# A change to a kernel

A Trainium2 kernel in Tile for eight cores. Each change is traced through the code before it is run; then its result is given, and at the end why.

## The inputs

From the reference program:

~~~python
kernel_name = 'mk_conv_attn_hybrid_d2_conv_nhwc256_r2_672dbb'
~~~

The reference program's inputs, by name, type and shape, before any split over the cores:

~~~text
x: bfloat16 [4, 32, 32, 128]
L0_conv_v_w: bfloat16 [128, 256]
L0_conv_v_b: bfloat16 [256]
L0_conv_qd_w: bfloat16 [128, 144]
L0_conv_qd_b: bfloat16 [144]
L0_conv_qs_w: bfloat16 [128, 72]
L0_conv_qw_w: bfloat16 [128, 72]
L0_conv_qw_b: bfloat16 [72]
L0_conv_out_w: bfloat16 [256, 128]
L0_conv_out_b: bfloat16 [128]
L0_conv_prior: bfloat16 [1, 1, 1, 1, 9, 2]
L0_conv_dscale: bfloat16 [1, 1, 1, 8, 1, 1]
L1_attn_W_x: bfloat16 [256, 128]
L1_attn_b_x: bfloat16 [256]
L1_attn_W_slice: bfloat16 [32, 32]
L1_attn_b_slice: bfloat16 [32]
L1_attn_W_temp: bfloat16 [1, 32]
L1_attn_b_temp: bfloat16 [1]
L1_attn_W_out: bfloat16 [128, 256]
L1_attn_b_out: bfloat16 [128]
L1_ffn_Wr: bfloat16 [128, 8]
L1_ffn_br: bfloat16 [8]
L1_ffn_ln_g: bfloat16 [8, 128]
L1_ffn_ln_b: bfloat16 [8, 128]
L1_ffn_W1: bfloat16 [8, 128, 512]
L1_ffn_b1: bfloat16 [8, 512]
L1_ffn_W2: bfloat16 [8, 512, 128]
L1_ffn_b2: bfloat16 [8, 128]
~~~

## The kernel

This version passes the check below. Parts that the changes do not touch are left out, as marked.

~~~python
import numpy as np
import ml_dtypes
import concourse.bass as bass
from concourse import mybir
F32 = mybir.dt.float32
BF = mybir.dt.bfloat16
F16 = mybir.dt.float16
U16 = mybir.dt.uint16
U32 = mybir.dt.uint32
A = mybir.AluOpType
AF = mybir.ActivationFunctionType
AX = mybir.AxisListType
TBL = 1 + 34 * 17
FRONT = 640
MAGIC = 12582912.0
LNL = float(np.log(-np.log(np.float32(1e-6))))
def input_shard_spec():
    return {"x": (("core_a", "core_b"), None, None, None)}
def _consts():
    ident = np.eye(128, dtype=np.float32)
    block = np.kron(np.eye(4), np.ones((32, 32))).astype(np.float32)
    gm = np.kron(np.eye(32), np.full((4, 4), 0.25)).astype(np.float32)
# ... lines 23 to 51 left out
class _Ordered:
    on = False
    def __init__(self, tc, eng):
        self._tc, self._eng, self._own = tc, eng, False
    def __getattr__(self, name):
        f = getattr(self._eng, name)
        if not (_Ordered.on or self._own) or name in ("partition_id", "snap"):
            return f
        def call(*a, **k):
            return self._tc.keep_in_program_order(f(*a, **k))
        return call
def kernel(tc, ins, outs):
    nc = tc.nc
    _Ordered.on = False
    V, S, T, Q = (_Ordered(tc, e) for e in (nc.vector, nc.scalar, nc.tensor, nc.sync))
    P = nc.gpsimd
# ... lines 68 to 75 left out
    with (
        tc.sbuf_pool(name="sb", bufs=1) as sb,
        tc.sbuf_pool(name="p2", bufs=1) as p2,
        tc.sbuf_pool(name="rot", bufs=2) as rot,
        tc.tile_pool(name="dr", bufs=1, space=bass.MemoryType.DRAM) as dr,
    ):
        p1_open = tc.sbuf_pool(name="p1", bufs=1)
        p1 = p1_open.__enter__()
# ... lines 84 to 86 left out
        K = tc.keep_in_program_order
        def bank(shape, dtype=F32):
            cnt[0] += 1
            return psp.tile(shape, dtype, name=f"pb{cnt[0]}", tag="pb")
# ... lines 91 to 96 left out
        xf = p1.tile([128, 8, 128], BF, name="xf")
        xo = sb.tile([128, 4, 128], BF, name="xo")
        cb = sb.tile([128, 400], BF, name="cb")
        c32 = sb.tile([128, 256], F32, name="c32")
        c16 = sb.tile([72, 72], F16, name="c16")
        tbl = p1.tile([72, 2, 512], F32, name="tbl")
        qdw = p1.tile([128, 144], BF, name="qdw")
        qsw = p1.tile([128, 72], BF, name="qsw")
        qww = p1.tile([128, 72], BF, name="qww")
        vw = p1.tile([128, 256], BF, name="vw")
        prs = p1.tile([9, 2], BF, name="prs")
        dsc = p1.tile([8, 1], BF, name="dsc")
        qb = p1.tile([72, 3], BF, name="qb")
        ows = sb.tile([128, 4, 128], BF, name="ows")
        vbr = p1.tile([8, 32], BF, name="vbr")
        w1 = p2.tile([128, 8, 512], BF, name="w1")
        w2 = sb.tile([128, 8, 4, 128], BF, name="w2")
# ... lines 114 to 121 left out
        P.dma_start(out=prs[:], in_=ins["L0_conv_prior"].rearrange("a b c d k t -> (a b c d k) t"))
        P.dma_start(out=dsc[:], in_=ins["L0_conv_dscale"].rearrange("a b c g d e -> (a b c g) (d e)"))
        P.dma_start(out=qb[:, 0:2], in_=ins["L0_conv_qd_b"].rearrange("(a b) -> a b", b=2))
        P.dma_start(out=qb[:, 2:3], in_=ins["L0_conv_qw_b"].rearrange("(a b) -> a b", b=1))
# ... lines 126 to 129 left out
        P.dma_start(out=vbr[:], in_=ins["L0_conv_v_b"].rearrange("(g c) -> g c", c=32))
        spr = p2.tile([128, 9, 128], BF, name="spr")
# ... lines 132 to 135 left out
        wxn = p2.tile([128, 2, 128], BF, name="wxn")
        nc.sync.dma_start(out=wxn[:], in_=ins["L1_attn_W_x"].rearrange("(a p) c -> p a c", p=128))
        won = p2.tile([128, 256], BF, name="won")
        nc.sync.dma_start(out=won[:], in_=ins["L1_attn_W_out"][:, :])
        wsn = p2.tile([32, 4, 32], BF, name="wsn")
# ... lines 141 to 143 left out
        bvr = p2.tile([4, 128], BF, name="bvr")
# ... lines 145 to 153 left out
        btB = p2.tile([128, 1], BF, name="btB")
        nc.sync.dma_start(out=btB[:], in_=ins["L1_attn_b_temp"][:].partition_broadcast(128))
        obr = sb.tile([1, 2, 128], BF, name="obr")
        nc.sync.dma_start(out=obr[:, 0], in_=ins["L0_conv_out_b"].rearrange("(o c) -> o c", o=1))
        nc.sync.dma_start(out=obr[:, 1], in_=ins["L1_attn_b_out"].rearrange("(o c) -> o c", o=1))
        bxB = p2.tile([128, 256], BF, name="bxB")
        nc.sync.dma_start(out=bxB[:], in_=ins["L1_attn_b_x"][:].partition_broadcast(128))
        wr = p2.tile([128, 8], BF, name="wr")
        nc.sync.dma_start(out=wr[:], in_=ins["L1_ffn_Wr"][:, :])
        brB = sb.tile([128, 8], BF, name="brB")
        nc.sync.dma_start(out=brB[:], in_=ins["L1_ffn_br"][:].partition_broadcast(128))
        fv = p2.tile([8, 2, 128], BF, name="fv")
        nc.sync.dma_start(out=fv[:, 0], in_=ins["L1_ffn_ln_g"][:, :])
        nc.sync.dma_start(out=fv[:, 1], in_=ins["L1_ffn_ln_b"][:, :])
        b1r = p2.tile([1, 8, 512], BF, name="b1r")
        nc.sync.dma_start(out=b1r[:], in_=ins["L1_ffn_b1"][:, :].unsqueeze(0))
        dh = p2.tile([128, 256], BF, name="dh")
        nc.sync.dma_start(out=dh[:], in_=dh_d[:, :])
        b2n = sb.tile([8, 128], BF, name="b2n")
        nc.sync.dma_start(out=b2n[:], in_=ins["L1_ffn_b2"][:, :])
        bxr = sb.tile([1, 256], BF, name="bxr")
        nc.sync.dma_start(out=bxr[:], in_=ins["L1_attn_b_x"].rearrange("(o c) -> o c", o=1))
        one = sb.tile([1, 128], BF, name="one")
        P.memset(one[:], 1.0)
        cns = sb.tile([128, 2], F32, name="cns")
        P.memset(cns[:, 0:1], 0.8)
        P.memset(cns[:, 1:2], 0.9)
        xe = p2.tile([128, 4, 128], F32, name="xe")
        xeb = p2.tile([128, 4, 128], BF, name="xeb")
        P.memset(xe[:, :, 127:128], 1.0)
# ... lines 184 to 189 left out
        mh = sb.tile([128, 4], F32, name="mh")
        P.memset(mh[:], -0.5)
        def rsqrt(out, var, eps):
            n = out.shape[-1]
            V.tensor_scalar(out=out, in0=var, scalar1=eps, scalar2=None, op0=A.add)
            P.tensor_tensor(out=out, in0=out, in1=mh[:, 0:n], op=A.pow)
        xT = bank([128, 1024], BF)
# ... lines 197 to 201 left out
        st = sb.tile([128, 2, 6], F32, name="st")
        for i in range(2):
            V.bn_stats(out=st[:, i], in_=xT[:, i * 512 : i * 512 + 512])
        mv = sb.tile([128, 2], F32, name="mv")
        V.bn_aggr(out=mv[:], in_=st[:])
        m2 = sb.tile([128, 2], F32, name="m2")
        V.tensor_copy(out=m2[:, 0:1], in_=mv[:, 0:1])
# ... lines 209 to 213 left out
        gs = sb.tile([128, 4], F32, name="gs")
        V.tensor_copy(out=gs[:, 0:2], in_=gp[:])
# ... lines 216 to 218 left out
        V.tensor_scalar(out=gs[:, 3:4], in0=gs[:, 2:3], scalar1=-1.0, scalar2=0.0, op0=A.mult, op1=A.max)
        rstd = sb.tile([128, 1], F32, name="rstd")
        rsqrt(rstd[:], gs[:, 3:4], 1e-5)
        nmr = sb.tile([128, 1], F32, name="nmr")
# ... lines 223 to 225 left out
        xno = p1.tile([128, 512], BF, name="xno")
        V.tensor_scalar(out=xno[:], in0=xoT[:], scalar1=rstd[:], scalar2=nmr[:], op0=A.mult, op1=A.add)
        xn = p1.tile([128, 1024], BF, name="xn")
        S.activation(out=xn[:], in_=xT[:], func=AF.Identity, scale=rstd[:], bias=nmr[:])
# ... lines 230 to 233 left out
        pvf = sb.tile([72, 4], F32, name="pvf")
        V.tensor_tensor(out=pvf[:, 0:2], in0=pvp[:, 0:2], in1=qb[:, 0:2], op=A.add)
        V.tensor_copy(out=pvf[:, 2:3], in_=pvp[:, 2:3])
        V.tensor_copy(out=pvf[:, 3:4], in_=qb[:, 2:3])
# ... lines 238 to 244 left out
        ft = lambda nm, dt=F32: p1.tile([72, 2, 256], dt, name=nm)
        sig, wgt = ft("sig"), ft("wgt", BF)
        for th in range(2):
# ... lines 248 to 250 left out
        for th in range(2):
# ... lines 252 to 260 left out
        vb = sb.tile([128, 4], F32, name="vb")
# ... lines 262 to 266 left out
        vt = sb.tile([128, FRONT + 4 * TBL, 2], BF, name="vt")
# ... lines 268 to 289 left out
        idt = p1.tile([72, 2, 16, 4, 16], F16, name="idt")
        wc = p1.tile([72, 2, 2, 256, 2], BF, name="wc")
        wdr = dr.tile([2, 8, 2, 9, 512], BF, name="wdr")
        w36 = p2.tile([128, 2, 512], BF, name="w36")
        P.memset(w36[:].rearrange("p a b -> p (a b)").bitcast(F32), 0.0)
        idx = sb.tile([128, 2, 4, 9, 16], U16, name="idx")
        w16 = lambda ap: ap.rearrange("p (h l) -> p h l", l=16)
        def prepare_a(th):
            h = lambda t_: t_[:, th]
            for pq, i, u, m in ((p_y, 1, uy, 6.0), (p_x, 0, ux, 3.0)):
                c = slice(th * 256, th * 256 + 256)
                V.scalar_tensor_tensor(
                    out=h(u), in0=pq[:, c], scalar=pvf[:, i : i + 1], in1=h(sig), op0=A.add, op1=A.mult
                )
                V.scalar_tensor_tensor(out=h(u), in0=h(u), scalar=m, in1=tbl[:, i, c], op0=A.mult, op1=A.add)
            V.tensor_scalar(out=h(uy), in0=h(uy), scalar1=0.0, scalar2=33.0, op0=A.max, op1=A.min)
            V.tensor_scalar(out=h(ux), in0=h(ux), scalar1=0.5, scalar2=17.0, op0=A.max, op1=A.min)
            V.tensor_scalar(out=h(fl), in0=h(uy), scalar1=-0.5, scalar2=MAGIC, op0=A.add, op1=A.add)
            V.tensor_scalar(out=h(ex), in0=h(ux), scalar1=MAGIC, scalar2=-MAGIC, op0=A.add, op1=A.add)
            V.tensor_scalar(out=h(ey), in0=h(fl), scalar1=-MAGIC, scalar2=0.0, op0=A.add, op1=A.max)
            V.tensor_tensor(out=h(dx), in0=h(ux), in1=h(ex), op=A.subtract)
            S.activation(out=h(ax), in_=h(dx), func=AF.Abs, scale=2.0)
        def send_weights(th):
            for cx in range(2):
                Q.dma_start(
                    out=w36[cx * 18 : cx * 18 + 18, th],
                    in_=wc[th * 54 : th * 54 + 18, th, cx].rearrange("p a b -> p (a b)"),
                )
            for cx in range(2):
                Q.dma_start(
                    out=wdr[th, :, cx].rearrange("g k n -> g k n"),
                    in_=wc[:, th, cx].rearrange("p a b -> p (a b)"),
                )
        def prepare_b(th):
            h = lambda t_: t_[:, th]
            V.tensor_scalar(out=h(ty), in0=h(ey), scalar1=17.0, scalar2=None, op0=A.mult)
            V.tensor_scalar(out=h(ty1), in0=h(ey), scalar1=17.0, scalar2=-1.0, op0=A.mult, op1=A.add)
            V.tensor_tensor(out=idt[:, th, :, 0], in0=w16(h(ex)), in1=w16(h(ty)), op=A.add)
            V.scalar_tensor_tensor(out=h(ox), in0=h(dx), scalar=0.0, in1=h(ex), op0=A.is_gt, op1=A.add)
            S.copy(out=idt[:, th, :, 1], in_=idt[:, th, :, 0])
            V.tensor_tensor(out=h(fy), in0=h(uy), in1=h(ey), op=A.subtract)
            V.tensor_tensor(out=idt[:, th, :, 2], in0=w16(h(ox)), in1=w16(h(ty1)), op=A.add)
            S.copy(out=idt[:, th, :, 3], in_=idt[:, th, :, 2])
            V.tensor_tensor(out=h(wj1), in0=h(fy), in1=h(wgt), op=A.mult)
            V.tensor_tensor(out=h(wj0), in0=h(wgt), in1=h(wj1), op=A.subtract)
            wjs = (wj0, wj1)
            for jj in (1, 0):
                V.tensor_tensor(out=wc[:, th, 1, :, jj], in0=h(ax), in1=h(wjs[jj]), op=A.mult)
            for jj in (1, 0):
                V.tensor_tensor(out=wc[:, th, 0, :, jj], in0=h(wjs[jj]), in1=wc[:, th, 1, :, jj], op=A.subtract)
            if th == 0:
                send_weights(0)
        def prepare_c(th):
            for h0 in (0, 8):
                ib = bank([128, 8, 4, 2, 9], F16)
                for q in range(8):
                    for gs in range(2):
                        T.transpose(
                            ib[gs * 64 : gs * 64 + 64, q].rearrange("p a b c -> p (a b c)"),
                            idt[:, th, h0 + q].rearrange("p a b -> p (a b)"),
                            c16[:],
                        )
                for gs in range(2):
                    pr = slice(gs * 64, gs * 64 + 64)
                    o_ = idx[pr, th, :, :, h0 : h0 + 8]
                    i_ = ib[pr, :, :, gs, :].rearrange("p h s k -> p s k h")
                    if gs or th:
                        S.copy(out=o_, in_=i_)
                    else:
                        V.tensor_copy(out=o_, in_=i_)
        wreps = {}
        def spread(th, s_):
            wreps[th, s_] = wrep = rot.tile([128, 9, 512], BF, name="wrep", bufs=5)
            if s_ == th * 3:
                return
            src = wdr[th, 2 * s_ : 2 * s_ + 2].rearrange("g c k n -> (g c) k n")
            for c in range(3):
                k3 = slice(c * 3, c * 3 + 3)
                Q.dma_start(out=wrep[:, k3], in_=src[:, k3].unsqueeze(1).to_broadcast([4, 32, 3, 512]))
        def spread_pe(th, k):
            wb = bank([128, 512])
            T.matmul(wb[:], lhsT=spr[:, k], rhs=w36[:, th], start=True, stop=True)
            S.copy(out=wreps[th, th * 3][:, k], in_=wb[:])
        prepare_a(0)
        prepare_b(0)
        prepare_c(0)
        for o_ in (Q, S, T, V):
            o_._own = True
        for s_ in range(3):
            spread(0, s_)
        wtl = p2.tile([128, 2, 32], BF, name="wtl")
        wsp = bank([128, 36], BF)
        T.transpose(wsp[:, 0:32], wsn[:].rearrange("p a b -> p (a b)"), idb[0:32, 0:32])
        T.transpose(wsp[:, 32:36], bvr[:], idb[0:4, 0:4])
        wtp = bank([128, 4, 128], BF)
        for hf in range(2):
            T.transpose(wtp[:, hf], wxn[:, hf], idb)
            T.transpose(wtp[:, 2 + hf], won[:, hf * 128 : hf * 128 + 128], idb)
        fvp = bank([128, 2, 8], BF)
        for i in range(2):
            T.transpose(fvp[:, i], fv[:, i], idb[0:8, 0:8])
        prepare_a(1)
        wtT = p2.tile([128, 4, 128], BF, name="wtT")
        fvT = p2.tile([128, 2, 8], F32, name="fvT")
        bv = p2.tile([128, 4], BF, name="bv")
        V.tensor_copy(out=bv[:], in_=wsp[:, 32:36])
        wsT = p2.tile([128, 32], BF, name="wsT")
        V.tensor_copy(out=wsT[:], in_=wsp[:, 0:32])
        V.tensor_copy(out=fvT[:], in_=fvp[:])
        bvf = p2.tile([128, 4], F32, name="bvf")
        V.tensor_copy(out=bvf[:, 0:3], in_=bv[:, 1:4])
        V.tensor_copy(out=bvf[:, 3:4], in_=btB[:])
        S.copy(out=wtT[:], in_=wtp[:])
        for k in range(9):
            spread_pe(0, k)
        bd = p2.tile([128, 2, 4, 32], BF, name="bd")
        V.tensor_tensor(
            out=bd[:, 0], in0=wsT[:].unsqueeze(1).to_broadcast([128, 4, 32]),
            in1=bm.rearrange("p (a b) -> p a b", b=32), op=A.mult,
        )
        V.tensor_scalar(
            out=bd[:, 1].rearrange("p a b -> p (a b)"), in0=bm, scalar1=bvf[:, 2:3], scalar2=None, op0=A.mult
        )
        prepare_b(1)
        send_weights(1)
        spread(0, 3)
        spread(1, 3)
        wcp = bank([128, 2, 2, 128])
        for hf in range(2):
            for i in range(2):
                T.matmul(
                    wcp[:, hf, i], lhsT=wxn[:, hf], rhs=bd[:, i].rearrange("p a b -> p (a b)"),
                    start=True, stop=True,
                )
        blp = bank([128, 2, 2])
        for i in range(2):
            T.matmul(blp[:, i], lhsT=bd[:, i].rearrange("p a b -> p (a b)"), rhs=bv[:, 0:2], start=True, stop=True)
        prepare_c(1)
        wcs = p2.tile([128, 2, 2, 128], BF, name="wcs")
        S.copy(out=wcs[:], in_=wcp[:])
        bl = p2.tile([128, 2, 2], F32, name="bl")
        blx = p2.tile([128, 4, 2], F32, name="blx")
        def biases():
            V.tensor_scalar(out=bl[:, 0], in0=blp[:, 0], scalar1=bvf[:, 1:2], scalar2=-LNL, op0=A.add, op1=A.add)
            V.tensor_scalar(out=bl[:, 1], in0=blp[:, 1], scalar1=bvf[:, 3:4], scalar2=None, op0=A.add)
            for i, (m, a) in enumerate(((-1.0, -0.4), (-1.0, 0.4), (1.0, 0.5), (1.0, 0.4))):
                V.tensor_scalar(out=blx[:, i], in0=bl[:, 1], scalar1=m, scalar2=a, op0=A.mult, op1=A.add)
        ids = p2.tile([128, 8], BF, name="ids")
        P.memset(ids[:], 0.0)
        scr = p2.tile([128, 8], BF, name="scr")
        V.tensor_copy(out=scr[:, 0:1], in_=ids[:, bass.ds(oth, 1)])
        _Ordered.on = True
        p1_open.__exit__(None, None, None)
        late_open = tc.sbuf_pool(name="late", bufs=1, reuse_waits="tile")
        sb = late_open.__enter__()
        tt = sb.tile([128, 4, 128], F32, name="tt")
        lnT = sb.tile([128, 2, 256], BF, name="lnT")
        eT = sb.tile([128, 2, 2, 256], BF, name="eT")
        nmx = sb.tile([128, 2, 2], F32, name="nmx")
        sums = sb.tile([128, 2, 2], F32, name="sums")
        m20 = sb.tile([128, 2, 128], F32, name="m20")
        f0 = sb.tile([128, 2], F32, name="f0")
        zx0 = sb.tile([128, 2], F32, name="zx0")
        own = sb.tile([128, 2, 2, 2], F32, name="own")
        msg = sb.tile([128, 264], U16, name="msg")
        vtu = vt[:].rearrange("p a b -> p (a b)").bitcast(U32)
        def stats(src, nm, ts):
            s6 = sb.tile([128, 4, 6], F32, name="s6" + nm)
            ag = sb.tile([128, 4, 2], F32, name="ag" + nm)
            for t in ts:
                V.bn_stats(out=s6[:, t], in_=src[:, t])
            for t in ts:
                V.bn_aggr(out=ag[:, t], in_=s6[:, t])
            return ag
        gats, accs = {}, {}
        def gather(th, s_):
            gats[th, s_] = G = rot.tile([128, 2304], U32, name="G", bufs=4)
            base = FRONT + s_ * TBL
            ix = idx[:, th, s_].rearrange("p a b -> p (a b)")
            for c in range(3):
                P.indirect_copy(
                    G[:, c * 768 : c * 768 + 768], vtu[:, base : base + TBL], ix[:, c * 48 : c * 48 + 48], True
                )
        def weigh(th, s_, c):
            if s_ == 0 and c == 0:
                accs[th] = acc = psp.tile([128, 2, 128], F32, name=f"acc{th}", tag="acc", bufs=2)
                for t in range(2):
                    T.matmul(
                        acc[:, t], lhsT=one[:], rhs=obr[:, 0], start=(t == 0), stop=False, skip_group_check=True
                    )
                for t in range(2):
                    T.matmul(
                        acc[:, t], lhsT=idb, rhs=xo[:, th * 2 + t], start=False, stop=False, skip_group_check=True
                    )
            gb = gats[th, s_][:].bitcast(BF)
            wf = wreps[th, s_][:].rearrange("p a b -> p (a b)")
            cs = slice(c * 1536, c * 1536 + 1536)
            (P if (th, s_, c) == (1, 3, 2) else V).tensor_tensor(out=gb[:, cs], in0=gb[:, cs], in1=wf[:, cs], op=A.mult)
            gj = gb.rearrange("p (n j) -> p n j", j=2)
            for k in range(c * 3, c * 3 + 3):
                for t in range(2):
                    c0 = k * 256 + t * 128
                    for jj in range(2):
                        T.matmul(
                            accs[th][:, t], lhsT=gj[:, c0 : c0 + 128, jj], rhs=ows[:, s_],
                            start=False, stop=(s_ == 3 and k == 8 and jj == 1), skip_group_check=True,
                        )
        def attend(th):
# ... lines 498 to 501 left out
            r1 = sb.tile([128, 2], F32, name="r1" + nm_)
            V.tensor_scalar(out=r1[:], in0=ag[:, 0:2, 1], scalar1=1e-5, scalar2=None, op0=A.add)
            S.activation(out=r1[:], in_=r1[:], func=AF.Ln)
            S.activation(out=r1[:], in_=r1[:], func=AF.Exp, scale=-0.5)
            h2 = slice(th * 2, th * 2 + 2)
            S.copy(out=tt[:, h2], in_=acc[:])
            yield "norm"
            ln = sb.tile([128, 2, 128], BF, name="ln" + nm_)
            for t in range(2):
# ... lines 511 to 513 left out
                )
            yield "ln"
            lnp = bank([128, 256], BF)
            for t in range(2):
                T.transpose(lnp[:, t * 128 : t * 128 + 128], ln[:, t], idb)
            copy(lnT[:, th], lnp[:])
            yield "lnT"
            tm = [bank([128, 256]) for _ in range(2)]
            lg = [bank([128, 256]) for _ in range(2)]
            for hf in range(2):
                T.matmul(tm[hf][:], lhsT=wcs[:, hf, 1], rhs=lnT[:, th], start=True, stop=True)
            for hf in range(2):
                T.matmul(lg[hf][:], lhsT=wcs[:, hf, 0], rhs=lnT[:, th], start=True, stop=True)
            xpp = bank([128, 2, 256])
            for t in range(2):
                T.matmul(xpp[:, t], lhsT=lnT[:, th, t * 128 : t * 128 + 128], rhs=wxT, start=True, stop=(th == 1))
                if th == 0:
                    T.matmul(xpp[:, t], lhsT=one[:], rhs=bxr[:], start=False, stop=True)
            yield "proj"
            tp = sb.tile([128, 2, 256], F32, name="tp" + nm_)
            lb = sb.tile([128, 2, 256], F32, name="lb" + nm_)
            for hf in range(2):
                h1 = slice(hf, hf + 1)
                if th:
                    V.tensor_scalar(
                        out=tp[:, hf], in0=tm[hf][:], scalar1=blx[:, 0, h1], scalar2=blx[:, 1, h1],
                        op0=A.max, op1=A.min,
                    )
                else:
                    S.activation(out=tp[:, hf], in_=tm[hf][:], func=AF.Relu, bias=blx[:, 3, h1])
                S.activation(out=lb[:, hf], in_=lg[hf][:], func=AF.Identity, bias=bl[:, 0, h1])
            yield "temp"
            for hf in range(2):
                if th:
                    S.activation(out=tp[:, hf], in_=tp[:, hf], func=AF.Ln, bias=blx[:, 2, hf : hf + 1])
                else:
                    S.activation(out=tp[:, hf], in_=tp[:, hf], func=AF.Relu, scale=-1.0, bias=cns[:, 0:1])
                    S.activation(out=tp[:, hf], in_=tp[:, hf], func=AF.Ln, scale=-1.0, bias=cns[:, 1:2])
                S.activation(out=tp[:, hf], in_=tp[:, hf], func=AF.Exp, scale=-1.0)
            xp = sb.tile([128, 2, 256], BF, name="xp" + nm_)
            if th == 0:
                S.copy(out=xp[:], in_=xpp[:])
            else:
                V.tensor_tensor(
                    out=xp[:], in0=xpp[:], in1=bxB[:].unsqueeze(1).to_broadcast([128, 2, 256]), op=A.add
                )
            yield "inv"
            z = sb.tile([128, 2, 256], F32, name="z" + nm_)
            zx = zx0 if th == 0 else sb.tile([128, 2], F32, name="zx1")
            for hf in range(2):
                h1 = slice(hf, hf + 1)
                V.tensor_tensor_reduce(
                    out=z[:, hf], in0=lb[:, hf], in1=tp[:, hf], scale=1.0, op0=A.mult, op1=A.max,
                    scalar=-3.0e38 if th == 0 else zx0[:, h1], accum_out=zx[:, h1],
                )
                V.tensor_scalar(out=nmx[:, th, h1], in0=zx[:, h1], scalar1=-1.0, scalar2=None, op0=A.mult)
                S.activation(
                    out=eT[:, th, hf], in_=z[:, hf], func=AF.Exp, bias=nmx[:, th, h1],
                    accum_out=sums[:, th, h1],
                )
            if th == 1:
                df = sb.tile([128, 2], F32, name="df")
                V.tensor_tensor(out=df[:], in0=nmx[:, 1], in1=nmx[:, 0], op=A.subtract)
                S.activation(out=f0[:], in_=df[:], func=AF.Exp)
            yield "exp"
            en = sb.tile([128, 2, 2, 128], BF, name="en" + nm_)
            for hf in range(2):
                enp = bank([128, 2, 128], BF)
                for t in range(2):
                    T.transpose(enp[:, t], eT[:, th, hf, t * 128 : t * 128 + 128], idb)
                copy(en[:, hf], enp[:])
            yield "en"
            ebd = sb.tile([128, 2, 128], BF, name="ebd" + nm_)
            m2p, etps = [], []
            for hf in range(2):
                c = slice(hf * 128, hf * 128 + 128)
                etp = bank([128, 128])
                for t in range(2):
                    T.matmul(etp[:], lhsT=xp[:, t, c], rhs=en[:, hf, t], start=(t == 0), stop=(t == 1))
                etps.append(etp)
                if th:
                    V.tensor_tensor(out=ebd[:, hf], in0=etp[:], in1=bm, op=A.mult)
            if th == 0:
                yield "et"
                for hf in range(2):
                    V.tensor_tensor(out=ebd[:, hf], in0=etps[hf][:], in1=bm, op=A.mult)
                yield "ebd"
            for hf in range(2):
                m2p.append(bank([128, 128]))
                T.matmul(m2p[hf][:], lhsT=ebd[:, hf], rhs=wtT[:, 2 + hf], start=True, stop=True)
                if th == 0:
                    S.copy(out=m20[:, hf], in_=m2p[hf][:])
            if th == 0:
                return
            V.tensor_tensor(out=sums[:, 0], in0=sums[:, 0], in1=f0[:], op=A.mult)
            V.tensor_copy(out=own[:, 0, 0], in_=nmx[:, 1])
            V.tensor_tensor(out=own[:, 0, 1], in0=sums[:, 0], in1=sums[:, 1], op=A.add)
            for hf in range(2):
                V.scalar_tensor_tensor(
                    out=msg[:, hf * 128 : hf * 128 + 128].bitcast(BF), in0=m20[:, hf],
                    scalar=f0[:, hf : hf + 1], in1=m2p[hf][:], op0=A.mult, op1=A.add,
                )
            V.tensor_copy(
                out=msg[:, 256:264].bitcast(F32), in_=own[:, 0].rearrange("p a b -> p (a b)")
            )
        for s_ in range(4):
            gather(0, s_)
        for c in range(3):
            weigh(0, 0, c)
            if c == 0:
                biases()
        ae = p2.tile([128, 8, 128], BF, name="ae")
        w1s = p2.tile([128, 8, 4, 128], BF, name="w1s")
        for e in range(8):
            S.activation(out=ae[:, e], in_=dh[:, 0:128], func=AF.Copy, scale=fvT[:, 0, e : e + 1])
        S.copy(out=ae[:, :, 127], in_=fvT[:, 1])
        wps = {}
        def first_pe(e):
            wps[e] = wp = bank([128, 512])
            T.matmul(wp[:], lhsT=ae[:, e], rhs=w1[:, e], start=True, stop=False)
            T.matmul(wp[:], lhsT=dh[0:1, 128:256], rhs=b1r[:, e], start=False, stop=True)
        def first_out(e):
            S.copy(out=w1s[:, e], in_=wps[e][:].rearrange("p (h k) -> p k h", k=4))
        def first(e):
            first_pe(e)
            first_out(e)
        S.preload_act_table_set("natural_log_exp_and_others")
        for i in range(9):
            weigh(0, 1 + i // 3, i % 3)
            if i >= 4:
                for k in range(2 * i - 8, min(2 * i - 6, 9)):
                    spread_pe(1, k)
        for s_ in range(3):
            spread(1, s_)
        wxT = wtT[:, 0:2].rearrange("p a b -> p (a b)")
        for s_ in range(4):
            gather(1, s_)
        a0 = attend(0)
        for i in range(12):
            weigh(1, i // 3, i % 3)
            if 3 <= i < 6:
                next(a0)
            if i == 6:
                for _ in range(3):
                    next(a0)
        Q.dma_start(out=w2[:], in_=ins["L1_ffn_W2"].rearrange("e (p k) d -> p e k d", k=4))
        a1 = attend(1)
        for w, to in (
            (a0, "exp"), (a1, "norm"), (a0, "en"), (a1, "ln"), (a1, "lnT"), (a0, "et"), (a1, "proj"),
            (a0, "ebd"), (a1, "temp"), (a1, "inv"), (a0, None), (a1, "exp"), (a1, "en"), (a1, None),
        ):
            assert next(w, None) == to
            if w is a1 and to == "norm":
                first(0)
# ... lines 668 to 674 left out
        hi = sb.tile([128, 2, 4, 128], BF, name="hi")
        for h2 in (slice(0, 2), slice(2, 4)):
            P.tensor_copy(out=hi[:, 0, h2], in_=tt[:, h2])
            P.tensor_tensor(out=hi[:, 1, h2], in0=tt[:, h2], in1=hi[:, 0, h2], op=A.subtract)
        every = sb.tile([128, 8, 264], U16, name="every")
        with tc.collective(replica_groups=groups, shared_outs=[every[:]], sems=1) as cc:
            (recv,) = cc.sems
            cc.remote_dma_broadcast_einops(every[:], msg[:], remote_sem=recv, repeat="R p f -> S p R f")
            wrp = bank([128, 8])
            T.matmul(wrp[:], lhsT=dh[:, 0:128], rhs=wr[:], start=True, stop=True)
            wrf = p2.tile([128, 8], F32, name="wrf")
            S.copy(out=wrf[:], in_=wrp[:])
# ... lines 687 to 699 left out
        peer = sb.tile([128, 256], U16, name="peer")
        slot = every[:, bass.ds(oth, 1), 0:256].rearrange("p o f -> p (o f)")
        pv = every[:].bitcast(F32)[:, bass.ds(oth, 1), 128:132].rearrange("p o f -> p (o f)")
        mm = sb.tile([128, 2], F32, name="mm")
        ff = sb.tile([128, 2, 2], F32, name="ff")
        V.tensor_tensor(out=mm[:], in0=own[:, 0, 0], in1=pv[:, 0:2], op=A.min)
        V.tensor_tensor(out=ff[:, 0], in0=mm[:], in1=own[:, 0, 0], op=A.subtract)
        V.tensor_tensor(out=ff[:, 1], in0=mm[:], in1=pv[:, 0:2], op=A.subtract)
        S.activation(out=ff[:], in_=ff[:], func=AF.Exp)
        V.tensor_copy(out=peer[:], in_=slot)
        ss = sb.tile([128, 2, 2], F32, name="ss")
        V.tensor_tensor(out=ss[:, 1], in0=pv[:, 2:4], in1=ff[:, 1], op=A.mult)
        V.tensor_tensor(out=ss[:, 0], in0=own[:, 0, 1], in1=ff[:, 0], op=A.mult)
        fo = sb.tile([128, 2, 2], F32, name="fo")
        sm = sb.tile([128, 2], F32, name="sm")
        V.tensor_tensor(out=sm[:], in0=ss[:, 0], in1=ss[:, 1], op=A.add)
        V.tensor_tensor(out=fo[:], in0=ff[:], in1=ff[:, 0:1].to_broadcast([128, 2, 2]), op=A.mult)
        cf = sb.tile([128, 2], F32, name="cf")
# ... lines 718 to 720 left out
        V.reciprocal(out=cf[:], in_=cf[:])
        V.tensor_tensor(out=fo[:], in0=fo[:], in1=cf[:].unsqueeze(1).to_broadcast([128, 2, 2]), op=A.mult)
        r2 = sb.tile([128, 2, 2, 128], BF, name="r2")
        ra = sb.tile([128, 2, 128], F32, name="ra")
        S.activation(out=ra[:, 1], in_=peer[:, 128:256].bitcast(BF), func=AF.Identity, scale=fo[:, 1, 1:2])
# ... lines 726 to 728 left out
        for hf in range(2):
# ... lines 730 to 735 left out
        t2 = sb.tile([128, 4, 128], F32, name="t2")
        qv = sb.tile([128, 2, 4], F32, name="qv")
        q2 = sb.tile([128, 4], F32, name="q2")
        s6 = sb.tile([128, 4, 6], F32, name="s6b")
        bg = sb.tile([128, 4, 2], F32, name="agb")
        for th in (1, 0):
# ... lines 742 to 748 left out
            h2 = slice(th * 2, th * 2 + 2)
            S.copy(out=t2[:, h2], in_=ap_[:])
            for t in range(th * 2, th * 2 + 2):
                V.bn_stats(out=s6[:, t], in_=ap_[:, t - th * 2])
            for t in range(th * 2, th * 2 + 2):
                V.bn_aggr(out=bg[:, t], in_=s6[:, t])
            V.tensor_scalar(
                out=qv[:, 1, h2], in0=bg[:, h2, 1], scalar1=1.0 + 1e-5, scalar2=1e-10, op0=A.mult, op1=A.add
            )
            S.activation(out=q2[:, h2], in_=qv[:, 1, h2], func=AF.Ln)
            S.activation(out=q2[:, h2], in_=q2[:, h2], func=AF.Exp, scale=-0.5)
            if th == 0:
                for e in range(5, 8):
# ... lines 762 to 770 left out
        xeT = sb.tile([128, 512], BF, name="xeT")
        for th in (1, 0):
            xbp = bank([128, 256], BF)
            for t in range(2):
                T.transpose(xbp[:, t * 128 : t * 128 + 128], xeb[:, th * 2 + t], idb)
            V.tensor_copy(out=xeT[:, th * 256 : th * 256 + 256], in_=xbp[:])
        _Ordered.on = False
        for t in range(4):
            P.tensor_scalar(
                out=xe[:, t, 0:127], in0=t2[:, t, 0:127], scalar1=bg[:, t, 0:1], scalar2=q2[:, t : t + 1],
                op0=A.subtract, op1=A.mult,
            )
        P.tensor_scalar(out=qv[:, 0], in0=bg[:, :, 1], scalar1=1e-5, scalar2=None, op0=A.add)
        P.tensor_tensor(out=qv[:, 0], in0=qv[:, 0], in1=mh[:], op=A.pow)
        iq2 = sb.tile([128, 4], F32, name="iq2")
        P.tensor_tensor(out=iq2[:], in0=qv[:, 1], in1=q2[:], op=A.mult)
        P.tensor_tensor(out=iq2[:], in0=iq2[:], in1=qv[:, 0], op=A.mult)
        ps_open.__exit__(None, None, None)
        psf_open = tc.psum_pool(name="psf", bufs=2, reuse_waits="tile")
        psf = psf_open.__enter__()
        hTs = {}
        def up(e):
            hT = rot.tile([128, 4, 512], BF, name="hT", bufs=4)
            hTs[e] = hT
            for k in range(2):
                hp = psf.tile([128, 2, 512], F32, name="hp")
                for i in range(2):
                    T.matmul(hp[:, i], lhsT=w1s[:, e, 2 * k + i], rhs=xeT[:], start=True, stop=True)
                S.activation(out=hT[:, 2 * k : 2 * k + 2], in_=hp[:], func=AF.Gelu)
        acc_in = [t2]
        def down(e):
            hT = hTs[e]
            yp = psf.tile([128, 4, 128], F32, name="yp")
            for k in range(4):
                for t in range(4):
                    T.matmul(
                        yp[:, t], lhsT=hT[:, k, t * 128 : t * 128 + 128], rhs=w2[:, e, k],
                        start=(k == 0 and t == 0), stop=(k == 3), skip_group_check=True,
                    )
            o = fin if e == 7 else res
            for t in range(4):
                V.scalar_tensor_tensor(
                    out=o[:, t], in0=yp[:, t], scalar=gw[:, t, e : e + 1],
                    in1=acc_in[0][:, t], op0=A.mult, op1=A.add,
                )
            acc_in[0] = o
        fin = sb.tile([128, 4, 128], BF, name="fin")
        res = sb.tile([128, 4, 128], F32, name="res")
        up(0)
        xep = psf.tile([128, 512], F32, name="xep", tag="m")
        for t in range(4):
            T.transpose(xep[:, t * 128 : t * 128 + 128], xe[:, t], idf)
        xef = sb.tile([128, 512], F32, name="xef")
        V.tensor_copy(out=xef[:], in_=xep[:])
        rp = psf.tile([128, 4, 8], F32, name="rp", tag="m")
        for t in range(4):
            T.matmul(rp[:, t], lhsT=xef[:, t * 128 : t * 128 + 128], rhs=wrf[:], start=True, stop=True)
        rl = sb.tile([128, 4, 8], F32, name="rl")
        mx = sb.tile([128, 4, 8], F32, name="mx")
        V.tensor_tensor(out=rl[:], in0=rp[:], in1=iq2[:].unsqueeze(2).to_broadcast([128, 4, 8]), op=A.mult)
        V.tensor_tensor(out=rl[:], in0=rl[:], in1=brB[:].unsqueeze(1).to_broadcast([128, 4, 8]), op=A.add)
        for t in range(4):
            V.max(out=mx[:, t], in_=rl[:, t])
        ms = sb.tile([128, 4], F32, name="ms")
        V.tensor_tensor(out=ms[:], in0=mx[:, :, 0], in1=mx[:, :, 1], op=A.add)
        re = sb.tile([128, 4, 8], F32, name="re")
        for t in range(4):
            V.tensor_scalar(
                out=re[:, t], in0=rl[:, t], scalar1=2.0, scalar2=ms[:, t : t + 1], op0=A.mult, op1=A.subtract
            )
        rk = sb.tile([128, 4, 8], F32, name="rk")
        V.tensor_tensor(out=rk[:], in0=rl[:], in1=mx[:, :, 1:2].to_broadcast([128, 4, 8]), op=A.is_ge)
        up(1)
        up(2)
        K(S.activation(out=re[:], in_=re[:], func=AF.Tanh, scale=0.5))
        V.tensor_scalar(out=re[:], in0=re[:], scalar1=0.5, scalar2=0.5, op0=A.mult, op1=A.add)
        gw = sb.tile([128, 4, 8], F32, name="gw")
        V.tensor_tensor(out=gw[:], in0=re[:], in1=rk[:], op=A.mult)
        gwb = sb.tile([128, 4, 8], BF, name="gwb")
        V.tensor_copy(out=gwb[:], in_=gw[:])
        down(0)
        for e in range(3, 8):
            up(e)
            down(e - 2)
            if e == 3:
                gtp = psf.tile([8, 4, 128], BF, name="gtp", tag="m")
                for t in range(4):
                    T.transpose(gtp[:, t], gwb[:, t], idb)
                gwT = sb.tile([8, 4, 128], BF, name="gwT")
                V.tensor_copy(out=gwT[:], in_=gtp[:])
            if e == 4:
                b2p = psf.tile([128, 4, 128], F32, name="b2p", tag="m")
                for t in range(4):
                    T.matmul(b2p[:, t], lhsT=gwT[:, t], rhs=b2n[:], start=True, stop=True)
                V.tensor_tensor(out=res[:], in0=b2p[:], in1=res[:], op=A.add)
        down(6)
        down(7)
        allo = rot.tile([128, 8, 512], BF, name="allo", tag="G", bufs=4)
        with tc.collective(replica_groups=groups, shared_outs=[allo[:]], sems=1) as cc:
            (recv,) = cc.sems
            cc.remote_dma_broadcast_einops(
# ... lines 872 to 876 left out
        nc.scalar.dma_start(out=od[:, 4:8], in_=allo[:, 4:8])
        late_open.__exit__(None, None, None)
        psf_open.__exit__(None, None, None)
~~~

## The check

Each version is built for the chip and then run in the instruction-level simulator with its race detector on. The run must end, and the outputs must be finite and agree with the reference within bounds. A version can fail by a data race, a semaphore race, a deadlock, NaN or inf, wrong values, a read of memory that it has not written, or a refusal by the build. The simulator fills memory that was never written with NaN and refuses most reads of bytes that still belong to an earlier tile. Tile gives a tile its slot at its first write; tiles of one tag take their slots in the order in which the code first writes them, while other ready work may be reordered; a deadlock over slots is found when the kernel is built.

## Change 1, to the kernel above

~~~diff
--- before.py
+++ after.py
@@ -175,9 +175,6 @@
         nc.sync.dma_start(out=bxr[:], in_=ins["L1_attn_b_x"].rearrange("(o c) -> o c", o=1))
         one = sb.tile([1, 128], BF, name="one")
         P.memset(one[:], 1.0)
-        cns = sb.tile([128, 2], F32, name="cns")
-        P.memset(cns[:, 0:1], 0.8)
-        P.memset(cns[:, 1:2], 0.9)
         xe = p2.tile([128, 4, 128], F32, name="xe")
         xeb = p2.tile([128, 4, 128], BF, name="xeb")
         P.memset(xe[:, :, 127:128], 1.0)
@@ -330,15 +327,15 @@
             V.tensor_tensor(out=h(fy), in0=h(uy), in1=h(ey), op=A.subtract)
             V.tensor_tensor(out=idt[:, th, :, 2], in0=w16(h(ox)), in1=w16(h(ty1)), op=A.add)
             S.copy(out=idt[:, th, :, 3], in_=idt[:, th, :, 2])
+            yield
             V.tensor_tensor(out=h(wj1), in0=h(fy), in1=h(wgt), op=A.mult)
             V.tensor_tensor(out=h(wj0), in0=h(wgt), in1=h(wj1), op=A.subtract)
             wjs = (wj0, wj1)
             for jj in (1, 0):
                 V.tensor_tensor(out=wc[:, th, 1, :, jj], in0=h(ax), in1=h(wjs[jj]), op=A.mult)
+            yield
             for jj in (1, 0):
                 V.tensor_tensor(out=wc[:, th, 0, :, jj], in0=h(wjs[jj]), in1=wc[:, th, 1, :, jj], op=A.subtract)
-            if th == 0:
-                send_weights(0)
         def prepare_c(th):
             for h0 in (0, 8):
                 ib = bank([128, 8, 4, 2, 9], F16)
@@ -371,7 +368,9 @@
             T.matmul(wb[:], lhsT=spr[:, k], rhs=w36[:, th], start=True, stop=True)
             S.copy(out=wreps[th, th * 3][:, k], in_=wb[:])
         prepare_a(0)
-        prepare_b(0)
+        for _ in prepare_b(0):
+            pass
+        send_weights(0)
         prepare_c(0)
         for o_ in (Q, S, T, V):
             o_._own = True
@@ -399,7 +398,6 @@
         bvf = p2.tile([128, 4], F32, name="bvf")
         V.tensor_copy(out=bvf[:, 0:3], in_=bv[:, 1:4])
         V.tensor_copy(out=bvf[:, 3:4], in_=btB[:])
-        S.copy(out=wtT[:], in_=wtp[:])
         for k in range(9):
             spread_pe(0, k)
         bd = p2.tile([128, 2, 4, 32], BF, name="bd")
@@ -410,8 +408,8 @@
         V.tensor_scalar(
             out=bd[:, 1].rearrange("p a b -> p (a b)"), in0=bm, scalar1=bvf[:, 2:3], scalar2=None, op0=A.mult
         )
-        prepare_b(1)
-        send_weights(1)
+        b1_ = prepare_b(1)
+        next(b1_)
         spread(0, 3)
         spread(1, 3)
         wcp = bank([128, 2, 2, 128])
@@ -424,34 +422,21 @@
         blp = bank([128, 2, 2])
         for i in range(2):
             T.matmul(blp[:, i], lhsT=bd[:, i].rearrange("p a b -> p (a b)"), rhs=bv[:, 0:2], start=True, stop=True)
-        prepare_c(1)
         wcs = p2.tile([128, 2, 2, 128], BF, name="wcs")
         S.copy(out=wcs[:], in_=wcp[:])
+        S.copy(out=wtT[:], in_=wtp[:])
         bl = p2.tile([128, 2, 2], F32, name="bl")
-        blx = p2.tile([128, 4, 2], F32, name="blx")
+        blx = p2.tile([128, 3, 2], F32, name="blx")
         def biases():
             V.tensor_scalar(out=bl[:, 0], in0=blp[:, 0], scalar1=bvf[:, 1:2], scalar2=-LNL, op0=A.add, op1=A.add)
             V.tensor_scalar(out=bl[:, 1], in0=blp[:, 1], scalar1=bvf[:, 3:4], scalar2=None, op0=A.add)
-            for i, (m, a) in enumerate(((-1.0, -0.4), (-1.0, 0.4), (1.0, 0.5), (1.0, 0.4))):
+            for i, (m, a) in enumerate(((-1.0, -0.4), (-1.0, 0.4), (1.0, 0.5))):
                 V.tensor_scalar(out=blx[:, i], in0=bl[:, 1], scalar1=m, scalar2=a, op0=A.mult, op1=A.add)
         ids = p2.tile([128, 8], BF, name="ids")
         P.memset(ids[:], 0.0)
         scr = p2.tile([128, 8], BF, name="scr")
         V.tensor_copy(out=scr[:, 0:1], in_=ids[:, bass.ds(oth, 1)])
         _Ordered.on = True
-        p1_open.__exit__(None, None, None)
-        late_open = tc.sbuf_pool(name="late", bufs=1, reuse_waits="tile")
-        sb = late_open.__enter__()
-        tt = sb.tile([128, 4, 128], F32, name="tt")
-        lnT = sb.tile([128, 2, 256], BF, name="lnT")
-        eT = sb.tile([128, 2, 2, 256], BF, name="eT")
-        nmx = sb.tile([128, 2, 2], F32, name="nmx")
-        sums = sb.tile([128, 2, 2], F32, name="sums")
-        m20 = sb.tile([128, 2, 128], F32, name="m20")
-        f0 = sb.tile([128, 2], F32, name="f0")
-        zx0 = sb.tile([128, 2], F32, name="zx0")
-        own = sb.tile([128, 2, 2, 2], F32, name="own")
-        msg = sb.tile([128, 264], U16, name="msg")
         vtu = vt[:].rearrange("p a b -> p (a b)").bitcast(U32)
         def stats(src, nm, ts):
             s6 = sb.tile([128, 4, 6], F32, name="s6" + nm)
@@ -526,37 +511,27 @@
                 T.matmul(lg[hf][:], lhsT=wcs[:, hf, 0], rhs=lnT[:, th], start=True, stop=True)
             xpp = bank([128, 2, 256])
             for t in range(2):
-                T.matmul(xpp[:, t], lhsT=lnT[:, th, t * 128 : t * 128 + 128], rhs=wxT, start=True, stop=(th == 1))
-                if th == 0:
-                    T.matmul(xpp[:, t], lhsT=one[:], rhs=bxr[:], start=False, stop=True)
+                T.matmul(xpp[:, t], lhsT=lnT[:, th, t * 128 : t * 128 + 128], rhs=wxT, start=True, stop=True)
             yield "proj"
             tp = sb.tile([128, 2, 256], F32, name="tp" + nm_)
             lb = sb.tile([128, 2, 256], F32, name="lb" + nm_)
             for hf in range(2):
                 h1 = slice(hf, hf + 1)
-                if th:
-                    V.tensor_scalar(
-                        out=tp[:, hf], in0=tm[hf][:], scalar1=blx[:, 0, h1], scalar2=blx[:, 1, h1],
-                        op0=A.max, op1=A.min,
-                    )
-                else:
-                    S.activation(out=tp[:, hf], in_=tm[hf][:], func=AF.Relu, bias=blx[:, 3, h1])
+                V.tensor_scalar(
+                    out=tp[:, hf], in0=tm[hf][:], scalar1=blx[:, 0, h1], scalar2=blx[:, 1, h1],
+                    op0=A.max, op1=A.min,
+                )
                 S.activation(out=lb[:, hf], in_=lg[hf][:], func=AF.Identity, bias=bl[:, 0, h1])
             yield "temp"
             for hf in range(2):
-                if th:
-                    S.activation(out=tp[:, hf], in_=tp[:, hf], func=AF.Ln, bias=blx[:, 2, hf : hf + 1])
-                else:
-                    S.activation(out=tp[:, hf], in_=tp[:, hf], func=AF.Relu, scale=-1.0, bias=cns[:, 0:1])
-                    S.activation(out=tp[:, hf], in_=tp[:, hf], func=AF.Ln, scale=-1.0, bias=cns[:, 1:2])
+                S.activation(out=tp[:, hf], in_=tp[:, hf], func=AF.Ln, bias=blx[:, 2, hf : hf + 1])
                 S.activation(out=tp[:, hf], in_=tp[:, hf], func=AF.Exp, scale=-1.0)
             xp = sb.tile([128, 2, 256], BF, name="xp" + nm_)
-            if th == 0:
-                S.copy(out=xp[:], in_=xpp[:])
-            else:
-                V.tensor_tensor(
-                    out=xp[:], in0=xpp[:], in1=bxB[:].unsqueeze(1).to_broadcast([128, 2, 256]), op=A.add
-                )
+            bias_x = lambda: V.tensor_tensor(
+                out=xp[:], in0=xpp[:], in1=bxB[:].unsqueeze(1).to_broadcast([128, 2, 256]), op=A.add
+            )
+            if th:
+                bias_x()
             yield "inv"
             z = sb.tile([128, 2, 256], F32, name="z" + nm_)
             zx = zx0 if th == 0 else sb.tile([128, 2], F32, name="zx1")
@@ -575,6 +550,8 @@
                 df = sb.tile([128, 2], F32, name="df")
                 V.tensor_tensor(out=df[:], in0=nmx[:, 1], in1=nmx[:, 0], op=A.subtract)
                 S.activation(out=f0[:], in_=df[:], func=AF.Exp)
+            if th == 0:
+                bias_x()
             yield "exp"
             en = sb.tile([128, 2, 2, 128], BF, name="en" + nm_)
             for hf in range(2):
@@ -620,8 +597,24 @@
             gather(0, s_)
         for c in range(3):
             weigh(0, 0, c)
-            if c == 0:
-                biases()
+            next(b1_, None)
+            if c == 1:
+                send_weights(1)
+                prepare_c(1)
+        biases()
+        p1_open.__exit__(None, None, None)
+        late_open = tc.sbuf_pool(name="late", bufs=1, reuse_waits="tile")
+        sb = late_open.__enter__()
+        tt = sb.tile([128, 4, 128], F32, name="tt")
+        lnT = sb.tile([128, 2, 256], BF, name="lnT")
+        eT = sb.tile([128, 2, 2, 256], BF, name="eT")
+        nmx = sb.tile([128, 2, 2], F32, name="nmx")
+        sums = sb.tile([128, 2, 2], F32, name="sums")
+        m20 = sb.tile([128, 2, 128], F32, name="m20")
+        f0 = sb.tile([128, 2], F32, name="f0")
+        zx0 = sb.tile([128, 2], F32, name="zx0")
+        own = sb.tile([128, 2, 2, 2], F32, name="own")
+        msg = sb.tile([128, 264], U16, name="msg")
         ae = p2.tile([128, 8, 128], BF, name="ae")
         w1s = p2.tile([128, 8, 4, 128], BF, name="w1s")
         for e in range(8):
@@ -654,8 +647,10 @@
             if 3 <= i < 6:
                 next(a0)
             if i == 6:
-                for _ in range(3):
-                    next(a0)
+                next(a0)
+            if i == 9:
+                next(a0)
+                next(a0)
         Q.dma_start(out=w2[:], in_=ins["L1_ffn_W2"].rearrange("e (p k) d -> p e k d", k=4))
         a1 = attend(1)
         for w, to in (
@@ -774,7 +769,6 @@
             for t in range(2):
                 T.transpose(xbp[:, t * 128 : t * 128 + 128], xeb[:, th * 2 + t], idb)
             V.tensor_copy(out=xeT[:, th * 256 : th * 256 + 256], in_=xbp[:])
-        _Ordered.on = False
         for t in range(4):
             P.tensor_scalar(
                 out=xe[:, t, 0:127], in0=t2[:, t, 0:127], scalar1=bg[:, t, 0:1], scalar2=q2[:, t : t + 1],
@@ -789,24 +783,28 @@
         psf_open = tc.psum_pool(name="psf", bufs=2, reuse_waits="tile")
         psf = psf_open.__enter__()
         hTs = {}
-        def up(e):
-            hT = rot.tile([128, 4, 512], BF, name="hT", bufs=4)
-            hTs[e] = hT
-            for k in range(2):
+        def up(e, ks=(0, 1)):
+            if 0 in ks:
+                hTs[e] = rot.tile([128, 4, 512], BF, name="hT", bufs=4)
+            hT = hTs[e]
+            for k in ks:
                 hp = psf.tile([128, 2, 512], F32, name="hp")
                 for i in range(2):
                     T.matmul(hp[:, i], lhsT=w1s[:, e, 2 * k + i], rhs=xeT[:], start=True, stop=True)
                 S.activation(out=hT[:, 2 * k : 2 * k + 2], in_=hp[:], func=AF.Gelu)
         acc_in = [t2]
+        yps = {}
         def down(e):
             hT = hTs[e]
-            yp = psf.tile([128, 4, 128], F32, name="yp")
+            yps[e] = yp = psf.tile([128, 4, 128], F32, name="yp")
             for k in range(4):
                 for t in range(4):
                     T.matmul(
                         yp[:, t], lhsT=hT[:, k, t * 128 : t * 128 + 128], rhs=w2[:, e, k],
                         start=(k == 0 and t == 0), stop=(k == 3), skip_group_check=True,
                     )
+        def gate(e):
+            yp = yps[e]
             o = fin if e == 7 else res
             for t in range(4):
                 V.scalar_tensor_tensor(
@@ -822,9 +820,12 @@
             T.transpose(xep[:, t * 128 : t * 128 + 128], xe[:, t], idf)
         xef = sb.tile([128, 512], F32, name="xef")
         V.tensor_copy(out=xef[:], in_=xep[:])
+        up(1, (0,))
         rp = psf.tile([128, 4, 8], F32, name="rp", tag="m")
         for t in range(4):
             T.matmul(rp[:, t], lhsT=xef[:, t * 128 : t * 128 + 128], rhs=wrf[:], start=True, stop=True)
+        up(1, (1,))
+        down(0)
         rl = sb.tile([128, 4, 8], F32, name="rl")
         mx = sb.tile([128, 4, 8], F32, name="mx")
         V.tensor_tensor(out=rl[:], in0=rp[:], in1=iq2[:].unsqueeze(2).to_broadcast([128, 4, 8]), op=A.mult)
@@ -840,31 +841,36 @@
             )
         rk = sb.tile([128, 4, 8], F32, name="rk")
         V.tensor_tensor(out=rk[:], in0=rl[:], in1=mx[:, :, 1:2].to_broadcast([128, 4, 8]), op=A.is_ge)
-        up(1)
+        S.activation(out=re[:], in_=re[:], func=AF.Tanh, scale=0.5)
         up(2)
-        K(S.activation(out=re[:], in_=re[:], func=AF.Tanh, scale=0.5))
         V.tensor_scalar(out=re[:], in0=re[:], scalar1=0.5, scalar2=0.5, op0=A.mult, op1=A.add)
         gw = sb.tile([128, 4, 8], F32, name="gw")
         V.tensor_tensor(out=gw[:], in0=re[:], in1=rk[:], op=A.mult)
         gwb = sb.tile([128, 4, 8], BF, name="gwb")
         V.tensor_copy(out=gwb[:], in_=gw[:])
-        down(0)
+        gate(0)
+        down(1)
+        gate(1)
         for e in range(3, 8):
             up(e)
-            down(e - 2)
             if e == 3:
                 gtp = psf.tile([8, 4, 128], BF, name="gtp", tag="m")
                 for t in range(4):
                     T.transpose(gtp[:, t], gwb[:, t], idb)
                 gwT = sb.tile([8, 4, 128], BF, name="gwT")
                 V.tensor_copy(out=gwT[:], in_=gtp[:])
+            down(e - 1)
             if e == 4:
                 b2p = psf.tile([128, 4, 128], F32, name="b2p", tag="m")
                 for t in range(4):
                     T.matmul(b2p[:, t], lhsT=gwT[:, t], rhs=b2n[:], start=True, stop=True)
                 V.tensor_tensor(out=res[:], in0=b2p[:], in1=res[:], op=A.add)
-        down(6)
+            gate(e - 1)
         down(7)
+        gate(7)
+        _Ordered.on = False
+        for o_ in (Q, S, T, V):
+            o_._own = False
         allo = rot.tile([128, 8, 512], BF, name="allo", tag="G", bufs=4)
         with tc.collective(replica_groups=groups, shared_outs=[allo[:]], sems=1) as cc:
             (recv,) = cc.sems
~~~

### Trace

1. The diff, in order.
 - `cns` (sb, two memsets) is removed.
 - `prepare_b` becomes a generator with two `yield`s and loses its inner `send_weights(0)`, which moves to the top level with the loop that drains `prepare_b(0)`.
 - `S.copy(out=wtT[:], in_=wtp[:])` moves from before `spread_pe(0, k)` to after the `wcs` copy, so one "pb" bank stays held longer.
 - `prepare_b(1)` becomes `b1_`, advanced once early and the rest inside the `weigh(0, 0, c)` loop. `send_weights(1)` and `prepare_c(1)` go at c == 1, `biases()` after the loop.
 - `blx` shrinks to [128, 3, 2].
 - The close of p1 and the opening of "late" (with the new `sb`) move below that loop.
 - `attend`: the clamp and `xp` bias of th 0 take the form th 1 had, with `bias_x` late for th 0; the `next(a0)` calls move to i = 6 and 9.
 - The FFN tail: `up` takes `ks`, `down` is split into `down` and `gate`, the order changes, and `_Ordered.on = False` moves to the end with `_own = False`.

2. Generator trips. `prepare_b(0)` runs whole under `for _ in`, then `send_weights(0)`; same instructions, same order. For th 1, `next(b1_)` stops after `idt[:, 1, :, 3]`. Loop c=0: `next` writes wj1, wj0 and `wc[:, 1, 1]`. c=1: `next` writes `wc[:, 1, 0]` and ends, the default `None` absorbing the end; then `send_weights(1)` reads a complete `wc[:, 1]`. c=2: an exhausted generator gives None. So both halves of `wc` and all four planes of `idt` are written before their readers in code order.

3. Pool lifetime. Do any p1 tiles get used after p1 closes? `idt`, `wc`, `wgt`, `fy`, `ax` are last used in `prepare_b(1)`, `send_weights(1)` and `prepare_c(1)`, all at c ≤ 1. The close comes after `biases()`. The late tiles are requested after that, and before `a0 = attend(0)`. `stats` and `attend` look up `sb` when called, so they get "late". `gather`, `weigh` and `spread` use `rot` and `psp` only. A late tile that reuses p1 bytes must wait for the last p1 users of those bytes, among them the DMAs of `send_weights(1)` where the bytes are `wc`'s; those wait on nothing from the late pool, so no circle forms.

4. Consumers of th 1's weights. `w36[:, 1]` is read by `spread_pe(1, k)` from i = 4 of the nine-trip loop, and `wdr[1]` by `spread(1, s_)` after it. Both follow `send_weights(1)`. `idx[:, 1]` is written in `prepare_c(1)` and read by `gather(1, s_)` later; `gather(0, s_)` reads `idx[:, 0]`, a disjoint range. The wrep order (0,1), (0,2), (0,0), (0,3), (1,3), then (1,0) is unaltered: `spread(1, 3)` only makes the tile.

5. Does the longer life of `wtp` starve the banks? The opening of `psp` is left out. A 2 KiB bank times 8 with two "acc" banks leaves at most six for "pb". In T's order: wsp, wtp, fvp, nine wb, wcp, blp. S runs in program order: nine wb copies, the `idt` copies, `wcs`, then `wtT`. If slots were handed out strictly by turn, wb number five or so would wait for `wtp` while the copy freeing `wtp` stood behind that wb's own copy, a circle. Slots, however, are given at first write to whatever is free, so order of first writes is kept while a freed bank serves any next tile. With wtp pinned, wb copies each release a bank and wcp and blp need two more. Two or three live banks beside wtp suffice. wsp and fvp are freed by V copies ahead of `bd`. This closes on free-slot allocation and is the place that leans most on it.

6. `blp` is held across `prepare_c(1)`, whose two `ib` banks are freed by S copies; `biases()` on V needs only `blp` and `bvf`. Outside `biases()`, `bl` and `blx` are first read at a0's "temp", now at i = 9. `blx` indices used are 0, 1, 2, in a tile of 3; no index 3 remains in the printed code.

7. Waits between engines in the new loop. V: weigh(0,0,0), wj and wc, weigh(0,0,1), wc, weigh(0,0,2). T: acc matmuls for c=0 and c=1, then the sixteen-transposes-per-bank of `prepare_c(1)`, then c=2. The transposes need `idt`, written before the loop. The weigh products need wrep (0,0), filled by earlier S copies, and G from P, whose `idx[:, 0]` is older. All edges point backward in code order.

8. Values of th 0. Old: x = relu(tm + b + 0.4), y = relu(0.8 - x), ln(0.9 - y), which is ln(0.5 + clip(tm + b, ±0.4)). New: clip tm between -b - 0.4 and -b + 0.4, then ln(· + b + 0.5). The same number, at least ln 0.1, so no NaN. The projection bias was a matmul of `one` by `bxr`; now `bxB` is added by V, one PSUM input and one SBUF input, legal. With `stop=True` each `xpp[:, t]` is a single matmul; the second's flag clears bits in the bank but not data, per the Trainium skill's PSUM page, and nothing accumulates there.

9. `bias_x` for th 0 runs before `yield "exp"`, and `xp` is read in the "et" step, after "en". The lambda holds this call's `xp` and `xpp`. Banks: tm 2, lg 2, xpp 1 from i = 6; tm and lg are freed at i = 9, xpp at "exp". Between i = 6 and 9 only `weigh` runs, on "acc". The yield names in order: norm, ln, lnT at 3 to 5, proj at 6, temp and inv at 9, so the assertion for "exp" holds. Four lines inside `attend` and lines 668 to 674 are left out.

10. FFN slots. Banks: hp 2x2, yp 2, m 2, total 8. m: xep, rp, gtp (xep's, freed by `xef`), b2p (freed by `rl`). yp: down 0, down 1, then down(2) needs gate(0), which precedes it on V and needs `gw`; `gw` needs Tanh, ahead of up(2)'s Gelu on S, and `re`, which needs rp, ahead of up(1,(1,)) on T. V runs gate 0 and gate 1 before the loop, and at e=3 the gwT copy and gate 2; T runs up 3, gtp, down 2. e=7: up 7, down 6, gate 6, then down 7 and gate 7 into `fin`. hT has 4 slots with at most two live.

11. Accumulation: gate(0) takes t2 to res; b2p is added once at e=4 after gate(2), before gate(3). `yps`, `gw`, `fin`, `res` exist before the first `gate` call. Dropping `K` on Tanh loses nothing: `S._own` is True until after gate(7), and so the former `_Ordered.on = False` changed nothing either. Afterwards ordering is released only for the final broadcast, where Tile tracks the data edges.

12. Space: `cns` goes, `blx` shrinks, no tile is added; pools keep their contents. `bxr` is loaded and unread, which is harmless.

13. Weighing: no fault found on the printed lines. The riskiest point is `wtp` held across `spread_pe(0, k)`, closed by slots coming from free banks at first write. The forecast is a pass, with a slot deadlock as the chief alternative.

Verdict before the run: it passes the check (chance of passing: 79 in 100).

### Result

The version passed the check.

## Why change 1 passed

A near version deadlocked:

~~~text
concourse.bass_interp.DeadlockException: Deadlock detected!
Tile G_798 (needed by I-799, InstIndirectCopy from kernel.py::468) is waiting for a slot of tag 'G' (without tag= or offset=, a tile's tag is its name) of pool 'rot' (bufs=4); all of that tag's slots are held by G_517, G_521, G_790, G_794.
If the tiles on a line above must be live at the same time, raise bufs= for their tag or give some of them another tag.
Core 0, ins I-495, BassTilePoolBoundary (release boundary of pool p1) from kernel.py::440 deadlocked waiting for instruction I-562, InstDMACopy from kernel.py::61 to complete in instruction I-495
[cut]
~~~

From that version to this one:

~~~diff
--- before.py
+++ after.py
@@ -438,17 +438,4 @@
         V.tensor_copy(out=scr[:, 0:1], in_=ids[:, bass.ds(oth, 1)])
         _Ordered.on = True
-        p1_open.__exit__(None, None, None)
-        late_open = tc.sbuf_pool(name="late", bufs=1, reuse_waits="tile")
-        sb = late_open.__enter__()
-        tt = sb.tile([128, 4, 128], F32, name="tt")
-        lnT = sb.tile([128, 2, 256], BF, name="lnT")
-        eT = sb.tile([128, 2, 2, 256], BF, name="eT")
-        nmx = sb.tile([128, 2, 2], F32, name="nmx")
-        sums = sb.tile([128, 2, 2], F32, name="sums")
-        m20 = sb.tile([128, 2, 128], F32, name="m20")
-        f0 = sb.tile([128, 2], F32, name="f0")
-        zx0 = sb.tile([128, 2], F32, name="zx0")
-        own = sb.tile([128, 2, 2, 2], F32, name="own")
-        msg = sb.tile([128, 264], U16, name="msg")
         vtu = vt[:].rearrange("p a b -> p (a b)").bitcast(U32)
         def stats(src, nm, ts):
@@ -616,4 +603,17 @@
                 prepare_c(1)
         biases()
+        p1_open.__exit__(None, None, None)
+        late_open = tc.sbuf_pool(name="late", bufs=1, reuse_waits="tile")
+        sb = late_open.__enter__()
+        tt = sb.tile([128, 4, 128], F32, name="tt")
+        lnT = sb.tile([128, 2, 256], BF, name="lnT")
+        eT = sb.tile([128, 2, 2, 256], BF, name="eT")
+        nmx = sb.tile([128, 2, 2], F32, name="nmx")
+        sums = sb.tile([128, 2, 2], F32, name="sums")
+        m20 = sb.tile([128, 2, 128], F32, name="m20")
+        f0 = sb.tile([128, 2], F32, name="f0")
+        zx0 = sb.tile([128, 2], F32, name="zx0")
+        own = sb.tile([128, 2, 2, 2], F32, name="own")
+        msg = sb.tile([128, 264], U16, name="msg")
         ae = p2.tile([128, 8, 128], BF, name="ae")
         w1s = p2.tile([128, 8, 4, 128], BF, name="w1s")
~~~

The place that could break most easily is the lifetime of pool p1. The rest of `prepare_b(1)`, `send_weights(1)` and `prepare_c(1)` now run inside the `weigh(0, 0, c)` loop, and they read p1 tiles such as `wc` and `idt`. `p1_open.__exit__(None, None, None)` now stands after that loop and after `biases()`, so every p1 access precedes the release in code order. The late tiles, requested afterwards, wait only on older work.

The near version differs only in leaving that close, with the opening of "late", before the loop. Its message shows I-495, the release boundary of p1, waiting for the later I-562, an `InstDMACopy` issued through the `_Ordered` wrapper. Counting tiles and instructions on from G_521, the tile of `gather(0, 3)`, I-562 is the first DMA of `send_weights(1)`, whose source is `wc`; `spread`, the other DMA user of `Q` nearby, reads no p1 tile. The 'G' line, with I-799 waiting for a slot, is likely a consequence, since weighing must finish before a G slot is freed. The message is cut, so the full circle is not printed.

The rule, that a pool's release waits for every access to its tiles, fits the message, which shows one such wait. Tile found the deadlock, so that version gave nothing to run on a chip.

The trace in hindsight. The forecast was right. Step 3 decided it: it listed p1 tiles still used at c ≤ 1 and closed the question with the position of the close after `biases()`. The run refuted no step, but two hold false details. Step 9 counts four lines left out of `attend`, where lines 511 to 513 are left out besides 498 to 501, seven in all. Step 3 says that `gather`, `weigh` and `spread` use `rot` and `psp` only, but they also read tiles of other pools, such as `idx` and `ows` of sb and `wdr` of `dr`; none of these is in p1, so its conclusion stands. Step 13 ranked `wtp` as the riskiest point, while the near version broke at the p1 boundary that step 3 had closed.

Step 5's bank count of "at most six" is only a bound, since the opening of `psp` is not printed; steps 9 and 13 lean on left-out lines of `attend` and on that pool. The pass settles the doubts about `wtp` and the FFN slots for this build and simulator run. It settles nothing about the chip, where this version is not run.

To carry over. When a change moves uses of a pool's tiles later, as with a generator resumed inside a later loop, check that the pool's close and the opening of the pool that reuses its space move after the last of those uses, DMAs included.
